# A change to a kernel

A Trainium2 kernel in raw Bass. Each change is traced through the code before it is run; then its result is given, and at the end why.

## The inputs

The reference program's inputs, by name, type and shape:

~~~text
L0_attn_x: float32 [1, 2048, 128]
L0_attn_W_disp: float32 [128, 256]
L0_attn_W_val: float32 [128, 128]
L0_attn_rel_pos_emb: float32 [64, 16]
L0_attn_W_strain: float32 [16, 16]
L0_attn_W_pos: float32 [16, 16]
L0_attn_W_bond: float32 [16, 1]
L0_attn_W_dmg: float32 [16, 16]
L0_attn_b_dmg: float32 [16]
L0_attn_W_dmg_out: float32 [16, 1]
L0_attn_b_dmg_out: float32 [1]
L0_attn_W_cproj: float32 [128, 128]
L0_ffn_m1: float32 [128, 64]
L0_ffn_m2: float32 [64, 8, 64]
L0_ffn_mb: float32 [8, 64]
L0_ffn_w1: float32 [128, 8, 64]
L0_ffn_w2: float32 [64, 8, 128]
L0_ffn_b2: float32 [128]
L1_attn_in_proj_w: float32 [512, 128]
L1_attn_out_proj_w: float32 [128, 256]
L1_attn_conv_w_f: float32 [256, 4]
L1_attn_conv_b_f: float32 [256]
L1_attn_x_proj_w_f: float32 [40, 256]
L1_attn_dt_proj_w_f: float32 [256, 8]
L1_attn_dt_proj_b_f: float32 [256]
L1_attn_A_log_f: float32 [256, 16]
L1_attn_D_f: float32 [256]
L1_attn_conv_w_r: float32 [256, 4]
L1_attn_conv_b_r: float32 [256]
L1_attn_x_proj_w_r: float32 [40, 256]
L1_attn_dt_proj_w_r: float32 [256, 8]
L1_attn_dt_proj_b_r: float32 [256]
L1_attn_A_log_r: float32 [256, 16]
L1_attn_D_r: float32 [256]
L1_ffn_Wg: float32 [128, 128]
L1_ffn_bg: float32 [128]
L1_ffn_We: float32 [8, 128, 128]
L1_ffn_be: float32 [8, 128]
L2_attn_in_proj_w: float32 [384, 128]
L2_attn_in_proj_b: float32 [384]
L2_attn_out_proj_w: float32 [128, 128]
L2_attn_out_proj_b: float32 [128]
L2_attn_Qp_w: float32 [64, 128]
L2_attn_Qp_b: float32 [64]
L2_attn_Kp_w: float32 [64, 128]
L2_attn_Kp_b: float32 [64]
L2_attn_Vp_w: float32 [128, 128]
L2_attn_Vp_b: float32 [128]
L2_attn_lam: float32 []
L2_attn_ff1_w: float32 [512, 128]
L2_attn_ff1_b: float32 [512]
L2_attn_ff2_w: float32 [128, 512]
L2_attn_ff2_b: float32 [128]
L2_attn_ln1_g: float32 [128]
L2_attn_ln1_b: float32 [128]
L2_attn_ln2_g: float32 [128]
L2_attn_ln2_b: float32 [128]
L2_ffn_w1_w: float32 [512, 128]
L2_ffn_w1_s: float32 [512]
L2_ffn_w2_w: float32 [512, 128]
L2_ffn_w2_s: float32 [512]
L2_ffn_h1_w: float32 [512, 512]
L2_ffn_h1_s: float32 [512]
L2_ffn_h2_w: float32 [512, 512]
L2_ffn_h2_s: float32 [512]
L2_ffn_w3_w: float32 [128, 512]
L2_ffn_w3_s: float32 [128]
L3_attn_w_qkv: float32 [384, 128]
L3_attn_w_o: float32 [128, 128]
L3_ffn_w_gate: int32 [384, 128]
L3_ffn_w_up: int32 [384, 128]
L3_ffn_w_down: int32 [128, 384]
~~~

## The kernel

This version passes the check below. Parts that the changes do not touch are left out, as marked.

~~~python
from contextlib import ExitStack
import concourse.bass as bass
from concourse import mybir
P = 128
T = 2048
TB = T // P
C = 128
CH = 512
NCH = T // CH
F32 = mybir.dt.float32
BF16 = mybir.dt.bfloat16
I32 = mybir.dt.int32
ALU = mybir.AluOpType
ACT = mybir.ActivationFunctionType
AX = mybir.AxisListType.X
# ... lines 16 to 18 left out
        self.eng, self.sem, self.n, self.base = eng, sem, 0, 0
# ... lines 20 to 32 left out
    def sb(self, name, shape, dt=F32):
        return self.ctx.enter_context(self.nc.sbuf_tensor(f"{self.tag}_{name}", shape, dt))
    def sem(self, name):
        return self.ctx.enter_context(self.nc.semaphore(f"{self.tag}_{name}"))
# ... lines 37 to 40 left out
    g.X = r.sb("x", [P, TB, C])
    g.hT = r.sb("hT", [C, T])
    g.ident = r.sb("ident", [P, P])
    g.ones = r.sb("ones", [P, P])
    g.eps = r.sb("eps", [P, 1])
    g.ps = ctx.enter_context(nc.psum_tensor("ps", [P, 8 * CH], F32))
# ... lines 47 to 62 left out
def layernorm_transpose(nc, g, tag, load=None, src=None, affine=None, natural=None, transposed=True):
    src = g.X if src is None else src
    with ExitStack() as ctx:
# ... lines 66 to 73 left out
        steps, var_ready, std_ready = r.sem("steps"), r.sem("var_ready"), r.sem("std_ready")
# ... lines 75 to 78 left out
        with nc.Block() as block:
# ... lines 80 to 85 left out
            def _(dve):
# ... lines 87 to 90 left out
                for b in range(TB):
                    last = dve.bn_aggr(mv[:, b, :], st[:, b, :])
# ... lines 93 to 103 left out
                for b in range(0, TB, 2):
                    ins = dve.tensor_scalar(xn[:, b, :], src[:, b, :], mv[:, b, 0:1], rs[:, b:b + 1], ALU.subtract, ALU.mult)
# ... lines 106 to 126 left out
            def _(pe):
                for b in range(TB if transposed else 0):
                    pe.wait_ge(norm_ready if b % 2 == 0 or affine is not None else norm_act, b // 2 + 1 if affine is None else TB // 2)
                    last = pe.transpose(g.ps[:, b * P:(b + 1) * P], xn[:, b, :], g.ident[:, :])
                    if b % 4 == 3:
                        last.then_inc(tr_ready, 1)
def bond_attention(nc, g, I):
    NH, HS, BD, W = 16, 8, 16, 64
    HH = P // BD
# ... lines 136 to 146 left out
    with ExitStack() as ctx:
# ... lines 148 to 259 left out
        L = r.sb("logits", [P, 2 * GPP, CH])
        E = r.sb("exps", [P, 4, W, HH])
        mx = r.sb("maxima", [P, 4, HH])
# ... lines 263 to 272 left out
        maxd, expd = r.sem("max_done"), r.sem("exp_done")
# ... lines 274 to 295 left out
        with nc.Block() as block:
# ... lines 297 to 393 left out
            def _(dve):
# ... lines 395 to 414 left out
                def logits(gi):
                    p = gi // GPP
                    if p >= 2 and gi % GPP == 0:
                        dve.wait_ge(filled, use("l", p - 2, LB - 1) + 1)
                    dve.wait_ge(tanh_done, gi + 1)
                    dve.wait_ge(reduced, TPG * (gi + 1))
                    dve.scalar_tensor_tensor(L[:, gi % (2 * GPP), :], th[:, gi % 2, :], -5.0, bank(3), ALU.mult,
                                             ALU.add).then_inc(logit_done, 1)
# ... lines 423 to 483 left out
                for s in range(NT):
# ... lines 485 to 496 left out
                    for c in range(4):
                        d = 16 * dg + 4 * c + n
                        ins = dve.scalar_tensor_tensor(out[:, c, :], src[:, c, :], pos[:, d:d + 1], bank(1), ALU.add, ALU.subtract)
# ... lines 500 to 521 left out
            def _(act):
                def exps(p):
                    act.wait_ge(emptied, use("l", p, LB - 1) + 1)
                    act.activation(E[:, :, :, :], E[:, :, :, :], ACT.Exp).then_inc(expd, 1)
                def a_of_t_sbuf(p):
# ... lines 527 to 530 left out
                    act.activation(atb[:, p % 2, :], A[:, hf, 0, PAD + q * CH:PAD + (q + 1) * CH], ACT.Identity,
                                   bias=nbd[:, :]).then_inc(atb_ready, 1)
# ... lines 533 to 550 left out
            def _(sp):
                sp.wait_ge(band_zeroed, 16 * 8)
                for p in range(NPH):
                    sp.wait_ge(expd, p + 1)
# ... lines 555 to 557 left out
                    for s in range(2):
                        dst = bass.AP(band.tensor, (p % 2 * 4 * P + s * W) * UB * HH + HH,
                                      [[(UB + 1) * HH, W], [P * UB * HH, 4], [1, W * HH]])
                        sp.dma_start(dst, E[s * W:(s + 1) * W, :, :, :].rearrange("p b d h -> p b (d h)")).then_inc(written, 16)
# ... lines 562 to 568 left out
def masked_ffn(nc, g, I):
    D1, D2, DL = 8, 64, 64
    DF = D1 * D2
    KC = DF // P
    with ExitStack() as ctx:
# ... lines 574 to 579 left out
        pri = r.sb("pri", [P, D2])
        lr = r.sb("lr", [DL + 1, T])
        def load(sp, s):
# ... lines 583 to 587 left out
            sp.dma_start(b2[:, :], I["L0_ffn_b2"].rearrange("(a c) -> a c", a=1).broadcast_to([P, C])).then_inc(s, 16)
            return 6
        layernorm_transpose(nc, g, "ln1", load)
        mx = r.sb("mx", [P, 2, D1])
        px = r.sb("px", [P, 2, D1])
        eq = r.sb("eq", [P, 2, DF])
        pr = r.sb("pr", [P, 2, DF])
        mid = r.sb("mid", [P, 2, DF])
        midT = r.sb("midT", [P, 2, DF])
        lr_ps, lr_sb, const, steps = r.sem("lr_in_psum"), r.sem("lr_copied"), r.sem("const_ready"), r.sem("steps")
        lgt, up, hot, tied, act_ready = r.sem("logits_in_psum"), r.sem("mid_in_psum"), r.sem("equal_found"), r.sem("priority_ready"), r.sem("mid_masked")
        tr, mt, yps, xad, eqd = r.sem("mid_transposed"), r.sem("midT_copied"), r.sem("y_in_psum"), r.sem("x_added"), r.sem("logits_read")
        xb = r.sem("x_biased")
        with nc.Block() as block:
            @block.gpsimd
            def _(pool):
                pool.iota(pri[:, :], [[-1, D2]], base=D2, channel_multiplier=0, allow_small_or_imprecise_dtypes=True).then_inc(const, 1)
                pool.tensor_tensor(g.X[:, :, :], g.X[:, :, :], b2[:, :].unsqueeze(1).broadcast_to([P, TB, C]), ALU.add).then_inc(xb, 1)
                pool.wait_ge(const, 2)
                for b in range(TB):
                    pool.wait_ge(hot, b + 1)
                    if b >= 2:
                        pool.wait_ge(act_ready, b - 1)
                    pool.tensor_tensor(pr[:, b % 2, :].rearrange("p (x y) -> p x y", x=D1), eq[:, b % 2, :].rearrange("p (x y) -> p x y", x=D1),
                                       pri[:, :].unsqueeze(1).broadcast_to([P, D1, D2]), ALU.mult).then_inc(tied, 1)
            @block.tensor
            def _(pe):
# ... lines 615 to 618 left out
                pe.wait_ge(const, 2)
                def logits(b):
                    if b >= 2:
                        pe.wait_ge(eqd, b - 1)
                    pe.matmul(g.ps[:, (b % 2) * CH:(b % 2 + 1) * CH], lr[:, b * P:(b + 1) * P], m2[:, :], start=True, stop=True).then_inc(lgt, 1)
                def middle(b):
                    if b >= 2:
                        pe.wait_ge(act_ready, b - 1)
                    pe.matmul(g.ps[:, (2 + b % 2) * CH:(3 + b % 2) * CH], g.hT[:, b * P:(b + 1) * P], w1[:, :], start=True, stop=True).then_inc(up, 1)
# ... lines 628 to 634 left out
                def last(b):
                    pe.wait_ge(mt, b + 1)
                    if b >= 2:
                        pe.wait_ge(xad, b - 1)
# ... lines 639 to 654 left out
            def _(act):
                act.wait_ge(lr_ps, 1)
                act.copy(lr[0:DL, :], g.ps[0:DL, 0:T]).then_inc(lr_sb, 1)
                for b in range(TB):
# ... lines 659 to 661 left out
                    act.copy(midT[:, b % 2, :], g.ps[:, (4 + b % 2) * CH:(5 + b % 2) * CH]).then_inc(mt, 1)
            @block.vector
            def _(dve):
                step = Steps(dve, steps)
                dve.memset(lr[DL:DL + 1, :], 1.0).then_inc(const, 1)
                grp = lambda ap: ap.rearrange("p (x y) -> p x y", x=D1)
                def mask(b):
                    lg = grp(g.ps[:, (b % 2) * CH:(b % 2 + 1) * CH])
                    dve.wait_ge(lgt, b + 1)
                    step(dve.tensor_reduce(mx[:, b % 2, :], lg, AX, ALU.max))
                    if b >= 2:
                        dve.wait_ge(tied, b - 1)
                    ins = dve.tensor_tensor(grp(eq[:, b % 2, :]), lg, mx[:, b % 2, :].unsqueeze(2).broadcast_to([P, D1, D2]), ALU.is_equal)
                    step(ins)
                    dve.nop().then_inc(hot, 1)
                    dve.nop().then_inc(eqd, 1)
# ... lines 678 to 687 left out
                def finish(b):
                    dve.wait_ge(yps, b + 1)
                    dve.tensor_tensor(g.X[:, b, :], g.X[:, b, :], g.ps[:, (6 + b % 2) * CH:(6 + b % 2) * CH + C], ALU.add).then_inc(xad, 1)
# ... lines 691 to 699 left out
def mamba(nc, g, I):
# ... lines 701 to 705 left out
    with ExitStack() as ctx:
# ... lines 707 to 740 left out
        with ExitStack() as ctx1:
# ... lines 742 to 748 left out
            ed, ud, ld_, steps, asteps, dtd = r1.sem("exp_done"), r1.sem("u_done"), r1.sem("ln_done"), r1.sem("steps"), r1.sem("act_steps"), r1.sem("dt_done")
            aready, stored = r1.sem("a_exp"), r1.sem("bc_stored")
            with nc.Block() as block:
# ... lines 752 to 758 left out
                def _(pe):
                    for h in range(HV):
                        for q in range(NCH):
                            mm = pe.matmul(g.ps[:, h * T + q * CH:h * T + (q + 1) * CH], win[:, h * P:(h + 1) * P],
                                           g.hT[:, q * CH:(q + 1) * CH], start=True, stop=True)
                        mm.then_inc(xps, 1)
                    pe.wait_ge(xcp, 2)
                    for i in range(2):
# ... lines 767 to 769 left out
                        for q in range(NCH):
# ... lines 771 to 775 left out
                        for h in range(HV):
                            for q in range(NCH):
# ... lines 778 to 781 left out
                def _(act):
                    act.activation(Al[:, :, :, :], Al[:, :, :, :], ACT.Exp).then_inc(aready, 1)
                    for h in range(HV):
                        act.wait_ge(xps, h + 1)
                        act.copy(xi[:, h, PADT:PADT + T], g.ps[:, h * T:(h + 1) * T]).then_inc(xcp, 1)
                    def copy_rows(i):
# ... lines 788 to 791 left out
                        act.copy(x3[:, :], g.ps[0:NB + R, 0:T]).then_inc(bccp, 1)
# ... lines 793 to 797 left out
                    for i in range(2):
                        for h in range(HV):
# ... lines 800 to 803 left out
                            act.activation(dtx[:, i, h, :], g.ps[:, h * T:(h + 1) * T], ACT.Relu, bias=bdt[:, i, h:h + 1]).then_inc(asteps, 1)
                            act.activation(e[:, h, :], g.ps[:, h * T:(h + 1) * T], ACT.Abs, bias=bdt[:, i, h:h + 1]).then_inc(vcp, 1)
                        for h in range(HV):
                            act.wait_ge(vcp, HV * i + h + 1)
                            act.activation(e[:, h, :], e[:, h, :], ACT.Exp, scale=-1.0).then_inc(ed, 1)
# ... lines 809 to 814 left out
                def _(dve):
                    step = Steps(dve, steps)
# ... lines 817 to 820 left out
                    for n in range(2 * HV):
# ... lines 822 to 825 left out
                        for k in range(1, KW):
                            ins = dve.scalar_tensor_tensor(xc[:, i, h, :], xi[:, h, at[k]:at[k] + T], cw[:, i, h, k:k + 1], xc[:, i, h, :],
                                                           ALU.mult, ALU.add)
                            if k < KW - 1:
                                step(ins)
                        ins.then_inc(convd, 1)
                    for i in range(2):
# ... lines 833 to 835 left out
                        for h in range(HV):
# ... lines 837 to 839 left out
                            step(dve.scalar_tensor_tensor(u[:, h, :], u[:, h, :], 1.0, e[:, h, :], ALU.subtract, ALU.subtract))
                            step(dve.tensor_tensor(dt[:, i, h, :], dt[:, i, h, :], u[:, h, :], ALU.subtract))
# ... lines 842 to 852 left out
        with ExitStack() as ctx2:
# ... lines 854 to 864 left out
            accd, y_read, s1 = r2.sem("accumulated"), r2.sem("y_read"), r2.sem("steps")
# ... lines 866 to 881 left out
            with nc.Block() as block:
                @block.sync
                def _(sp):
                    for k in range(M // HV):
                        gr, i, half, n, h = place(HV * k)
                        at = slice(half * TH, (half + 1) * TH)
                        if k >= NBS:
                            sp.wait_ge(dbd, HV * (k - NBS + 1))
                        sp.dma_start(Bs[:, k % NBS, :], bcd[i, n, at].unsqueeze(0).broadcast_to([P, TH])).then_inc(b_loaded[k % NBS], 16)
                        if k >= NCS:
                            wait_weighed(sp, HV * (k - NCS + 1))
                        sp.dma_start(Cs[:, k % NCS, :], bcd[i, NS + n, at].unsqueeze(0).broadcast_to([P, TH])).then_inc(c_loaded[k % NCS], 16)
# ... lines 894 to 916 left out
                def _(act):
                    for m in range(M):
# ... lines 919 to 923 left out
                        act.activation(hpair(m), dt[:, i, h, half * TH:(half + 1) * TH], ACT.Exp,
                                       scale=Al[:, i, h, n:n + 1]).then_inc(dad, 1)
                @block.tensor
                def _(pe):
                    for m in range(M):
# ... lines 929 to 935 left out
                        for q in range(2):
                            mm = pe.matmul(g.ps[:, (4 + 2 * h + q) * CH:(5 + 2 * h + q) * CH], g.ident[:, :],
# ... lines 938 to 940 left out
                def _(dve):
                    step = Steps(dve, s1)
                    def scan(m):
                        gr, i, half, n, h = place(m)
                        view = slice(None, None, -1) if i else slice(None)
# ... lines 946 to 965 left out
                    def gather(gr):
                        _, i, half, _, _ = place(gr * SPG)
                        at = slice(half * TH, (half + 1) * TH)
# ... lines 969 to 982 left out
                            weigh(m)
                        if m % SPG == HV - 1 and m > SPG:
                            gather(m // SPG - 1)
                    gather(NG - 1)
        with ExitStack() as ctx3:
            r3 = Room(nc, ctx3, "l1o")
            sz = r3.sb("sz", [P, HV, T])
            zps, szd, gd, yps, xad = r3.sem("z_in_psum"), r3.sem("silu_done"), r3.sem("gated"), r3.sem("y_in_psum"), r3.sem("x_added")
            with nc.Block() as block:
                @block.tensor
                def _(pe):
                    for h in range(HV):
                        for q in range(NCH):
                            pe.matmul(g.ps[:, h * T + q * CH:h * T + (q + 1) * CH], win[:, DI + h * P:DI + (h + 1) * P],
                                      g.hT[:, q * CH:(q + 1) * CH], start=True, stop=True).then_inc(zps, 1)
                    for b in range(TB):
                        pe.wait_ge(gd, HV * NCH)
                        pe.wait_ge(szd, HV * NCH)
                        if b >= 2:
                            pe.wait_ge(xad, b - 1)
                        for h in range(HV):
                            mm = pe.matmul(g.ps[:, (b % 2) * CH:(b % 2) * CH + C], U[:, h, b * P:(b + 1) * P], wout[:, h, :],
                                           start=(h == 0), stop=(h == HV - 1))
                        mm.then_inc(yps, 1)
                @block.scalar
                def _(act):
                    for n in range(HV * NCH):
                        act.wait_ge(zps, n + 1)
                        h, q = divmod(n, NCH)
                        act.activation(sz[:, h, q * CH:(q + 1) * CH], g.ps[:, n * CH:(n + 1) * CH], ACT.Silu).then_inc(szd, 1)
                @block.vector
                def _(dve):
                    for n in range(HV * NCH):
                        h, q = divmod(n, NCH)
                        dve.wait_ge(szd, n + 1)
                        dve.tensor_tensor(U[:, h, q * CH:(q + 1) * CH], U[:, h, q * CH:(q + 1) * CH], sz[:, h, q * CH:(q + 1) * CH],
                                          ALU.mult).then_inc(gd, 1)
                    for b in range(TB):
                        dve.wait_ge(yps, b + 1)
# ... lines 1022 to 1129 stand in the diff
G4 = NH // 4
QC = 1024
NQ = T // QC
SEG = TB * 4
NSEG = G4 * NQ
NPT, NST = 8, 3
ACC = NST * QC
HB = TB // 2
def head_prepare(nc, g, ctx, tag, wqkv, bias, q_scale, k_scale, early):
    BOUND = 40.0
    r = Room(nc, ctx, tag)
    hd = Shared()
    Qs = hd.Qs = r.sb("Qs", [KR, NQ, 4, QC], BF16)
    Ks = hd.Ks = r.sb("Ks", [KR, 2, 4, T], BF16)
    Va = hd.Va = r.sb("Va", [P, TB, NH, HS + 1])
    hd.q_in = q_in = [r.sem("q_stacked0"), r.sem("q_stacked1")]
    hd.k_in = k_in = [r.sem("k_stacked0"), r.sem("k_stacked1")]
    hd.QIN, hd.KIN = QIN, KIN = 16 * (9 + 1), 16 * 9
    hd.sums = nc.dram_tensor(f"{tag}_sums", [NH, HS + 1, T], F32, kind="Internal").ap()
    parts = nc.dram_tensor(f"{tag}_parts", [2, 3, P, T], BF16, kind="Internal").ap()
    mparts = nc.dram_tensor(f"{tag}_mparts", [3, NH, T], BF16, kind="Internal").ap()
    def rows_of(sp, i, hg, dst, cols, sem):
        heads = slice(hg * 4 * HS, (hg + 1) * 4 * HS)
        for a in range(3):
            for b in range(3):
                rows = slice((3 * a + b) * HS, (3 * a + b + 1) * HS)
                sp.dma_start(dst[rows], parts[i, (a, b)[i], heads, cols].rearrange("(h e) t -> e h t", e=HS)).then_inc(sem, 16)
    def stack_q(sp, hg, qc, sem, guard=True):
        cols = slice(qc * QC, (qc + 1) * QC)
        rows_of(sp, 0, hg, Qs[:, qc, :, :], cols, sem)
        if guard:
            sp.dma_start(Qs[PR:KR, qc, :, :], mparts[:, hg * 4:hg * 4 + 4, cols]).then_inc(sem, 16)
    def stack_k(sp, hg, slot, sem):
        rows_of(sp, 1, hg, Ks[:, slot, :, :], slice(0, T), sem)
    def stack_next(sp, seg):
        hg, qc = divmod(seg, NQ)
        if hg + 1 < G4:
            stack_q(sp, hg + 1, qc, q_in[qc])
        if qc == NQ - 1 and hg + 2 < G4:
            stack_k(sp, hg + 2, hg % 2, k_in[hg % 2])
# ... lines 1170 to 1176 left out
    with ExitStack() as ctxg:
# ... lines 1178 to 1181 left out
        def split_guard(dve, step, split):
            for p_ in range(3):
                step(dve.tensor_copy(mp[:, p_, :], mT[:, :]))
                if p_ < 2:
                    step(dve.tensor_tensor(mT[:, :], mT[:, :], mp[:, p_, :], ALU.subtract))
            dve.sem_inc(split, 1)
# ... lines 1188 to 1192 left out
        with ExitStack() as ctx1:
            r1 = Room(nc, ctx1, tag + "p")
            f32 = r1.sb("f32", [P, 2, T])
            pt = r1.sb("pt", [P, 2 * NCH, 3, CH], BF16)
# ... lines 1197 to 1201 left out
            qps, qcp, steps, split, stored = r1.sem("qk_in_psum"), r1.sem("qk_copied"), r1.sem("steps"), r1.sem("split"), [r1.sem("parts_stored0"), r1.sem("parts_stored1")]
# ... lines 1203 to 1205 left out
            with nc.Block() as block:
# ... lines 1207 to 1216 left out
                def _(pe):
                    for i in range(2):
                        for q in range(NCH):
                            mm = pe.matmul(g.ps[:, i * T + q * CH:i * T + (q + 1) * CH], wqkv[:, i, :], g.hT[:, q * CH:(q + 1) * CH],
# ... lines 1221 to 1223 left out
                    for i in (1, 2):
# ... lines 1225 to 1227 left out
                        for q in range(NCH):
                            mm = pe.matmul(g.ps[0:NH, T + q * CH:T + (q + 1) * CH], sel[:, :], sq[:, q * CH:(q + 1) * CH], start=True, stop=True)
                        mm.then_inc(nps, 1)
                    for b in range(TB):
                        mm = pe.matmul(g.ps[:, b * P:(b + 1) * P], g.hT[:, b * P:(b + 1) * P], wqkv[:, 2, :], start=True, stop=True)
                    mm.then_inc(vps, 1)
                    pe.wait_ge(und, 2)
                    pe.matmul(g.ps[0:1, T:T + NH], kmax[:, 1:2], g.ident[0:NH, 0:NH], start=True, stop=True).then_inc(ups, 1)
                @block.scalar
                def _(act):
                    for i, s in enumerate((q_scale, k_scale)):
                        act.wait_ge(qps, i + 1)
                        b = 0.0 if bias is None else bias[i]
                        act.activation(f32[:, i, :], g.ps[:, i * T:(i + 1) * T], ACT.Identity, bias=b, scale=s).then_inc(qcp, 1)
                    for n, (i, s) in enumerate(((1, k_scale), (0, q_scale))):
                        if n:
                            act.wait_ge(nps, 1)
                        b = 0.0 if bias is None else bias[i]
                        act.activation(sq[:, :], g.ps[:, i * T:(i + 1) * T], ACT.Square, bias=b, scale=s).then_inc(squared, 1)
                    act.wait_ge(nps, 2)
                    act.activation(mT[:, :], g.ps[0:NH, T:2 * T], ACT.Sqrt, scale=kmax[:, 0:1]).then_inc(und, 1)
                @block.vector
                def _(dve):
                    step = Steps(dve, steps)
                    dve.memset(onesb[:, :], 1.0).then_inc(onesd, 1)
                    step(dve.memset(Va[:, :, :, :], 1.0))
                    for i in range(2):
                        dve.wait_ge(qcp, i + 1)
                        for q in range(NCH):
                            cols = slice(q * CH, (q + 1) * CH)
                            m = i * NCH + q
                            for p_ in range(3):
                                step(dve.tensor_copy(pt[:, m, p_, :], f32[:, i, cols]))
                                if p_ < 2:
                                    step(dve.tensor_tensor(f32[:, i, cols], f32[:, i, cols], pt[:, m, p_, :], ALU.subtract))
                            dve.nop().then_inc(split, 1)
                        if i == 0:
                            dve.wait_ge(nps, 1)
                            dve.tensor_reduce(kmax[:, 0:1], g.ps[0:NH, T:2 * T], AX, ALU.max).then_inc(kmd, 1)
                    dve.wait_ge(und, 1)
                    step(dve.tensor_reduce(kmax[:, 1:2], mT[:, :], AX, ALU.max))
                    step(dve.tensor_scalar(mT[:, :], mT[:, :], -1.0, None, ALU.mult))
                    dve.sem_inc(und, 1)
                    dve.wait_ge(ups, 1)
                    step(dve.tensor_reduce(umax[:, NH:NH + 1], g.ps[0:1, T:T + NH], AX, ALU.max))
# ... lines 1273 to 1277 left out
                    if bias is None:
                        dve.tensor_copy(vdst, vsrc).then_inc(vcp, 1)
                    else:
                        for b in range(TB):
                            ins = dve.tensor_tensor(Va[:, b, :, 0:HS], g.ps[:, b * P:(b + 1) * P].rearrange("p (h e) -> p h e", e=HS),
                                                    bias[2].rearrange("p (h e) -> p h e", e=HS), ALU.add)
                        ins.then_inc(vcp, 1)
                @block.sync
                def _(sp):
                    sp.wait_ge(onesd, 1)
                    sp.dma_start(Ks[PR:KR, :, :, :].rearrange("p s h t -> p (s h) t"),
                                 onesb[:, :].unsqueeze(1).broadcast_to([3, 2 * 4 * NCH, CH])).then_inc(ones_in, 16)
                    for m in range(2 * NCH):
                        i, q = divmod(m, NCH)
# ... lines 1292 to 1294 left out
                    for i in range(2):
                        sp.wait_ge(stored[i], 16 * 3 * NCH)
# ... lines 1297 to 1302 left out
        with ExitStack() as ctx2:
            r2 = Room(nc, ctx2, tag + "m")
            mx = r2.sb("mx", [P, NH, TB])
            sps, mxd, tr, steps, split, mst = r2.sem("scores_in_psum"), r2.sem("max_done"), r2.sem("max_transposed"), r2.sem("steps"), r2.sem("split"), r2.sem("max_stored")
            gstk = r2.sem("group_stacked")
            GROUP = 16 * 9 * (NQ + 1)
            HB = TB // NQ
            with nc.Block() as block:
                @block.tensor
                def _(pe):
                    flag = pe.value_load(over[0:1, 0:1], min_val=0, max_val=1)
                    with pe.If(flag > 0):
                        for h in range(NH):
                            if h % 4 == 0:
                                pe.wait_ge(gstk, GROUP * (h // 4 + 1))
                            for qc in range(NQ):
                                with pe.Fori(0, HB // 2) as j:
                                    for k in range(2):
                                        pe.wait_ge(mxd, j * 2 + (h * TB + qc * HB + k + 1))
                                        for q in range(NCH):
# ... lines 1323 to 1326 left out
                        for b in range(TB):
                            mm = pe.transpose(g.ps[0:NH, b * P:(b + 1) * P], mx[:, :, b], g.ident[:, :])
                        mm.then_inc(tr, 1)
                @block.vector
                def _(dve):
                    flag = dve.value_load(over[0:1, 0:1], min_val=0, max_val=1)
                    with dve.If(flag > 0):
                        dve.sem_inc(mxd, 2)
                        for h in range(NH):
                            with dve.Fori(0, TB // 2) as j:
                                for k in range(2):
                                    dve.wait_ge(sps, j * 2 + (h * TB + k + 1))
                                    dve.tensor_reduce(mx[:, h, bass.ds(j * 2 + k, 1)], g.ps[:, k * T:(k + 1) * T], AX, ALU.max, negate=True).then_inc(mxd, 1)
                        dve.wait_ge(tr, 1)
                        step = Steps(dve, steps)
# ... lines 1342 to 1363 left out
def head_scores(pe, g, hd, pT, sps, expd, n, j):
# ... lines 1365 to 1368 left out
    if turn >= NST:
        pe.wait_ge(expd, turn - NST + 1)
# ... lines 1371 to 1375 left out
        mm = pe.matmul(g.ps[:, slot * QC + c * CH:slot * QC + (c + 1) * CH], hd.Ks[:, hg % 2, j, kt * P:(kt + 1) * P],
                       hd.Qs[:, qc, j, c * CH:(c + 1) * CH], start=True, stop=True)
    mm.then_inc(sps, 1)
def head_values(pe, g, hd, pT, expd, accr, pvd, n, c):
    seg, kt = divmod(n, TB)
    hg = seg // NQ
    if c == 0:
        pe.wait_ge(expd, 4 * n + 4)
# ... lines 1384 to 1386 left out
        mm = pe.matmul(g.ps[32 * j:32 * j + HS + 1, ACC + c * CH:ACC + (c + 1) * CH],
                       hd.Va[:, kt, hg * 4 + j, :], pT[:, (4 * n + j) % NPT, c * CH:(c + 1) * CH],
                       start=(kt == 0), stop=(kt == TB - 1))
# ... lines 1390 to 1399 left out
def head_exps(act, g, pT, sps, expd, pvd, first, last):
    for n in range(first * TB, last * TB):
        for j in range(4):
# ... lines 1403 to 1407 left out
            act.activation(pT[:, turn % NPT, :], g.ps[:, slot * QC:(slot + 1) * QC], ACT.Exp).then_inc(expd, 1)
def head_attention(nc, g, tag, wqkv, bias, q_scale, k_scale, out_scale, OT):
    with ExitStack() as ctx:
# ... lines 1411 to 1416 left out
        sps, expd, accr = r3.sem("scores_in_psum"), r3.sem("exp_done"), [r3.sem("acc_read0"), r3.sem("acc_read1")]
        pvd = [r3.sem("pv_done0"), r3.sem("pv_done1")]
        steps, azero, kept, back = r3.sem("steps"), r3.sem("acc_zeroed"), r3.sem("sums_stored"), [r3.sem("sums_loaded0"), r3.sem("sums_loaded1")]
        with nc.Block() as block:
# ... lines 1421 to 1425 left out
            def _(sp):
                hd.stack_first(sp)
                for seg in range(NSEG):
                    hg, qc = divmod(seg, NQ)
                    sp.wait_ge(expd, (seg + 1) * SEG)
# ... lines 1431 to 1439 left out
                    sp.dma_start(den[rows, qc, :], sums[hg * 4:hg * 4 + 4, HS:HS + 1, cols].broadcast_to([4, HS, QC])).then_inc(back[seg % 2], 16)
# ... lines 1441 to 1462 left out
def find_cut(dve, step, E, kk, R, drain):
# ... lines 1464 to 1467 left out
    for b in range(NB):
        for k in range(2):
            ins = dve.bn_stats(st[:, b, k, :], E[:, b, k * (T // 2):(k + 1) * (T // 2):2])
    step(ins)
    for b in range(NB):
        ins = dve.bn_aggr(mv[:, b, :], st[:, b, :, :].rearrange("p k s -> p (k s)"))
# ... lines 1474 to 1517 left out
def find_rest(dve, step, E, R, found, kept, drain):
# ... lines 1519 to 1522 left out
    for b in range(HB):
# ... lines 1524 to 1528 left out
        if b:
            dve.sem_inc(found, 1)
# ... lines 1531 to 1535 left out
    dve.sem_inc(found, 1)
def keep_by_bisection(dve, step, E, kk, room, kept):
# ... lines 1538 to 1567 left out
    dve.sem_inc(kept, HB)
def dual_attention(nc, g, I):
# ... lines 1570 to 1573 left out
    with ExitStack() as ctx:
# ... lines 1575 to 1579 left out
        with ExitStack() as ctxh:
# ... lines 1581 to 1592 left out
            def load(sp, s):
                sp.dma_start(w[:, :, :].rearrange("c i o -> c (i o)"), I["L2_attn_in_proj_wT"]).then_inc(s, 16)
                sp.dma_start(bqk[:, :], I["L2_attn_in_proj_b"][0:2 * C].rearrange("(i p) -> p i", p=P), allow_slow_non_contiguous=True).then_inc(s, 16)
                sp.dma_start(bv[:, :], I["L2_attn_in_proj_b"][2 * C:3 * C].rearrange("(a c) -> a c", a=1).broadcast_to([P, C])).then_inc(s, 16)
                sp.dma_start(bp[:, 0:1], I["L2_attn_Qp_b"].rearrange("(p a) -> p a", a=1), allow_slow_non_contiguous=True).then_inc(s, 16)
                sp.dma_start(bp[:, 1:2], I["L2_attn_Kp_b"].rearrange("(p a) -> p a", a=1), allow_slow_non_contiguous=True).then_inc(s, 16)
                sp.dma_start(lam[:, 0:1], I["L2_attn_lam"].rearrange("(p a) -> p a", a=1).broadcast_to([P, 1]), allow_slow_non_contiguous=True).then_inc(s, 16)
# ... lines 1600 to 1623 left out
            E = rs.sb("E", [P, HB, T])
            mx = rs.sb("mx", [P, HB])
            ssum = rs.sb("ssum", [P, HB])
            S = Shared()
# ... lines 1628 to 1633 left out
            hps, expd, accr = he.sem("scores_in_psum"), he.sem("exp_done"), [he.sem("acc_read0"), he.sem("acc_read1")]
            pvd, kept_o = [he.sem("pv_done0"), he.sem("pv_done1")], he.sem("sums_stored")
            for half in range(2):
                blocks = range(half * HB, (half + 1) * HB)
                with ExitStack() as ctx2:
# ... lines 1639 to 1645 left out
                    with nc.Block() as block:
# ... lines 1647 to 1680 left out
                        def _(act):
# ... lines 1682 to 1685 left out
                            for b in range(HB):
                                act.wait_ge(mxd, b + 1)
                                side = (b + 1) % 2
                                act.activation(E[:, b, :], g.ps[:, side * T:(side + 1) * T], ACT.Exp, bias=mx[:, b:b + 1],
                                               accum_out=S.Z[:, b:b + 1]).then_inc(exd, 1)
# ... lines 1691 to 1707 left out
                with ExitStack() as ctx3:
# ... lines 1709 to 1716 left out
                    steps, fsteps, gsteps, kept, found = r3.sem("steps"), r3.sem("fast_steps"), r3.sem("general_steps"), r3.sem("rows_kept"), r3.sem("rest_found")
# ... lines 1718 to 1775 left out
                with ExitStack() as ctx4:
# ... lines 1777 to 1785 left out
                    vin, summed, steps, fin = r4.sem("v_loaded"), r4.sem("rows_summed"), r4.sem("steps"), r4.sem("sparse_done")
                    tr, pcp, ops, ocp, otr = r4.sem("p_transposed"), r4.sem("p_copied"), r4.sem("values_done"), r4.sem("values_copied"), r4.sem("values_transposed")
                    oin, divided, yps = r4.sem("sums_loaded"), r4.sem("divided"), r4.sem("y_in_psum")
                    NT = HQ * TB
                    with nc.Block() as block:
# ... lines 1791 to 1855 left out
                        def _(dve):
# ... lines 1857 to 1861 left out
                            def share(q):
# ... lines 1863 to 1868 left out
                                for j in range(4):
                                    b = half * HB + 4 * q + j
                                    ins = dve.scalar_tensor_tensor(dense[:, b, :], g.ps[:, (6 + q) * CH + j * P:(6 + q) * CH + (j + 1) * P],
# ... lines 1872 to 1875 left out
                            if half:
                                for q in range(NCH):
                                    dve.wait_ge(yps, q + 1)
                                    part = dense[:, 4 * q:4 * q + 4, :]
# ... lines 1880 to 1889 left out
        with ExitStack() as ctx4:
# ... lines 1891 to 1893 left out
            add, fps, rel, yps, yd = r4.sem("src_added"), r4.sem("ff_in_psum"), r4.sem("relu_done"), r4.sem("y_in_psum"), r4.sem("y_done")
# ... lines 1895 to 1932 left out
def ternary_ffn(nc, g, I):
    H = 512
    K = H // P
    with ExitStack() as ctx:
# ... lines 1937 to 1959 left out
        zps, gel = r.sem("hidden_in_psum"), r.sem("gelu_done")
        yps, ysc, xad = r.sem("y_in_psum"), r.sem("y_scaled"), r.sem("x_added")
        N1 = K * NCH
        with nc.Block() as block:
# ... lines 1964 to 1999 left out
            def _(act):
# ... lines 2001 to 2005 left out
                for i in range(2 * N1):
# ... lines 2007 to 2011 left out
                    act.activation(dst[:, m, q * CH:(q + 1) * CH], g.ps[:, (4 + i % 4) * CH:(5 + i % 4) * CH], ACT.Gelu,
                                   scale=sc[:, 2 + layer, m:m + 1]).then_inc(gel, 1)
# ... lines 2014 to 2027 left out
def int8_ffn(nc, g, I):
# ... lines 2029 to 2032 left out
    with ExitStack() as ctx:
# ... lines 2034 to 2048 left out
        yps, xad = r.sem("y_in_psum"), r.sem("x_added")
# ... lines 2050 to 2093 left out
def plain_attention(nc, g, I):
    S = T
# ... lines 2096 to 2107 left out
        yps, xad = r.sem("y_in_psum"), r.sem("x_added")
# ... lines 2109 to 2135 left out
def build_program(nc, I, out, layers=LAYERS):
# ... lines 2137 to 2168 left out
    I = {k[3:]: nc.dram_tensor(k, a.shape, mybir.dt.from_np(a.dtype), kind="ExternalInput").ap() for k, a in arrays.items()}
# ... lines 2170 to 2173 left out
~~~

## The check

Each version is built for the chip and then run in the instruction-level simulator with its race detector on. The run must end, and the outputs must be finite and agree with the reference within bounds. A version can fail by a data race, a semaphore race, a deadlock, NaN or inf, wrong values, a read of memory that it has not written, or a refusal by the build. The simulator fills memory that was never written with NaN and refuses most reads of bytes that still belong to an earlier tile.

## Change 1, to the kernel above

~~~diff
--- before.py
+++ after.py
@@ -1022,108 +1022,173 @@
                         dve.tensor_tensor(g.X[:, b, :], g.X[:, b, :], g.ps[:, (b % 2) * CH:(b % 2) * CH + C], ALU.add).then_inc(xad, 1)
 def gated_experts(nc, g, I):
     E = 8
+    ROUND = 12582912.0
     with ExitStack() as ctx:
         r = Room(nc, ctx, "l1f")
         wg = r.sb("wg", [C, C])
-        bg = r.sb("bg", [P, C])
+        bg = r.sb("bg", [1, C])
         we = r.sb("we", [C, E, C])
         be = r.sb("be", [E, C])
         pri = r.sb("pri", [P, C])
         def load(sp, s):
             sp.dma_start(wg[:, :], I["L1_ffn_Wg"]).then_inc(s, 16)
-            sp.dma_start(bg[:, :], I["L1_ffn_bg"].rearrange("(a c) -> a c", a=1).broadcast_to([P, C])).then_inc(s, 16)
+            sp.dma_start(bg[:, :], I["L1_ffn_bg"].rearrange("(a c) -> a c", a=1)).then_inc(s, 16)
             sp.dma_start(we[:, :, :], I["L1_ffn_We"].rearrange("e d f -> d e f")).then_inc(s, 16)
             sp.dma_start(be[:, :], I["L1_ffn_be"]).then_inc(s, 16)
             return 4
         layernorm_transpose(nc, g, "ln3", load)
-        lg = r.sb("lg", [P, TB, C])
-        ex = r.sb("ex", [P, TB, C])
-        eq = r.sb("eq", [P, TB, C])
+        ex = r.sb("ex", [P, C])
+        eq = r.sb("eq", [P, 4, C])
         mx = r.sb("mx", [P, TB])
+        nmx = r.sb("minus_mx", [P, TB])
+        se = r.sb("sum_of_exps", [P, TB])
         pr = r.sb("prob", [P, TB])
-        px = r.sb("px", [P, TB])
+        px = r.sb("px", [P, 4])
+        fl = r.sb("whole_eighths", [P, 4])
         oh = r.sb("oh", [P, TB, E])
-        ohT = r.sb("ohT", [E, TB, P])
-        acc = r.sb("acc", [P, 2, C])
+        ohT = r.sb("ohT", [E, 2, CH])
+        acc = r.sb("acc", [P, 2, 4, C])
+        o = r.sb("o", [P, 2, C])
         z = r.sb("z", [P, 2, E, C])
         y = r.sb("y", [P, 2, C])
-        const, steps, lps, sub, expd, hot = r.sem("const_ready"), r.sem("steps"), r.sem("logits_in_psum"), r.sem("max_subtracted"), r.sem("exp_done"), r.sem("expert_known")
-        otr, ocp, zps, zrd, bps, bcp = r.sem("onehot_transposed"), r.sem("onehot_copied"), r.sem("z_in_psum"), r.sem("z_read"), r.sem("bias_in_psum"), r.sem("bias_copied")
+        const, steps, lps, sub, expd, hot = r.sem("const_ready"), r.sem("steps"), r.sem("logits_in_psum"), r.sem("max_negated"), r.sem("exp_done"), r.sem("expert_known")
+        otr, ocp, zps, bps, bcp = r.sem("onehot_transposed"), r.sem("onehot_copied"), r.sem("z_in_psum"), r.sem("bias_in_psum"), r.sem("bias_copied")
+        zrd = [r.sem("z_masked_by_vector"), r.sem("z_masked_by_scalar")]
         xad, yd, probd, psteps = r.sem("x_added"), r.sem("chosen_done"), r.sem("prob_ready"), r.sem("pool_steps")
+        def logits_at(b):
+            q = b // 4
+            return g.ps[:, (q % 2) * CH + (b % 4) * C:(q % 2) * CH + (b % 4 + 1) * C]
+        def z_at(b):
+            return 4 * CH + (b % 2) * 2 * CH
         with nc.Block() as block:
             @block.gpsimd
             def _(pool):
                 psteps_ = Steps(pool, psteps)
                 pool.iota(pri[:, :], [[-1, C]], base=C, channel_multiplier=0, allow_small_or_imprecise_dtypes=True).then_inc(const, 1)
-                pool.wait_ge(probd, 1)
                 for b in range(TB):
                     pool.wait_ge(yd, b + 1)
-                    pool.wait_ge(bcp, b + 1)
-                    psteps_(pool.tensor_tensor(acc[:, b % 2, :], acc[:, b % 2, :], y[:, b % 2, :], ALU.add))
-                    psteps_(pool.tensor_scalar(acc[:, b % 2, :], acc[:, b % 2, :], 0.0, pr[:, b:b + 1], ALU.max, ALU.mult))
-                    pool.tensor_tensor(g.X[:, b, :], g.X[:, b, :], acc[:, b % 2, :], ALU.add).then_inc(xad, 1)
+                    pool.wait_ge(bcp, b // 4 + 1)
+                    pool.wait_ge(probd, b // 4 + 1)
+                    psteps_(pool.tensor_tensor(o[:, b % 2, :], acc[:, b // 4 % 2, b % 4, :], y[:, b % 2, :], ALU.add))
+                    psteps_(pool.tensor_scalar(o[:, b % 2, :], o[:, b % 2, :], 0.0, pr[:, b:b + 1], ALU.max, ALU.mult))
+                    pool.tensor_tensor(g.X[:, b, :], g.X[:, b, :], o[:, b % 2, :], ALU.add).then_inc(xad, 1)
             @block.tensor
             def _(pe):
-                for b in range(TB):
-                    mm = pe.matmul(g.ps[:, b * P:(b + 1) * P], g.hT[:, b * P:(b + 1) * P], wg[:, :], start=True, stop=True)
-                    if b % 4 == 3:
-                        mm.then_inc(lps, 1)
-                pe.wait_ge(hot, 1)
-                for b in range(TB):
-                    mm = pe.transpose(g.ps[0:E, T + b * P:T + (b + 1) * P], oh[:, b, :], g.ident[:, :])
-                mm.then_inc(otr, 1)
-                pe.wait_ge(ocp, 1)
-                for b in range(TB):
-                    o = (b % 2) * 2 * CH
+                def logits(q):
+                    if q >= 2:
+                        pe.wait_ge(hot, q - 1)
+                        pe.wait_ge(expd, 4 * (q - 1))
+                    for b in range(4 * q, 4 * q + 4):
+                        pe.matmul(logits_at(b), g.hT[:, b * P:(b + 1) * P], wg[:, :], start=True, stop=False)
+                        mm = pe.matmul(logits_at(b), g.ones[0:1, :], bg[:, :], start=False, stop=True)
+                    mm.then_inc(lps, 1)
+                def experts(b):
                     if b >= 2:
-                        pe.wait_ge(zrd, b - 1)
-                        pe.wait_ge(bcp, b - 1)
-                    pe.matmul(g.ps[:, (4 + b % 2) * CH:(4 + b % 2) * CH + C], ohT[:, b, :], be[:, :], start=True, stop=True).then_inc(bps, 1)
+                        pe.wait_ge(zrd[b % 2], b // 2)
                     for k in range(2):
-                        mm = pe.matmul(g.ps[:, o + k * CH:o + (k + 1) * CH], g.hT[:, b * P:(b + 1) * P],
+                        mm = pe.matmul(g.ps[:, z_at(b) + k * CH:z_at(b) + (k + 1) * CH], g.hT[:, b * P:(b + 1) * P],
                                        we[:, 4 * k:4 * k + 4, :].rearrange("d e f -> d (e f)"), start=True, stop=True)
                     mm.then_inc(zps, 1)
+                def bias(q):
+                    pe.wait_ge(hot, q + 1)
+                    if q:
+                        pe.wait_ge(ocp, q)
+                    for b in range(4):
+                        mm = pe.transpose(g.ps[0:E, 2 * CH + b * P:2 * CH + (b + 1) * P], oh[:, 4 * q + b, :], g.ident[:, :])
+                    mm.then_inc(otr, 1)
+                    pe.wait_ge(ocp, q + 1)
+                    if q:
+                        pe.wait_ge(bcp, q)
+                    for b in range(4):
+                        mm = pe.matmul(g.ps[:, 3 * CH + b * C:3 * CH + (b + 1) * C], ohT[:, q % 2, b * P:(b + 1) * P], be[:, :],
+                                       start=True, stop=True)
+                    mm.then_inc(bps, 1)
+                logits(0)
+                logits(1)
+                experts(0)
+                experts(1)
+                for q in range(NCH):
+                    bias(q)
+                    if q + 2 < NCH:
+                        logits(q + 2)
+                    for b in range(4 * q + 2, min(4 * q + 6, TB)):
+                        experts(b)
             @block.scalar
             def _(act):
-                act.wait_ge(sub, 1)
-                act.activation(ex[:, :, :], lg[:, :, :], ACT.Exp).then_inc(expd, 1)
-                act.wait_ge(otr, 1)
-                act.copy(ohT[:, :, :].rearrange("e b t -> e (b t)"), g.ps[0:E, T:2 * T]).then_inc(ocp, 1)
-                for b in range(TB):
-                    act.wait_ge(bps, b + 1)
+                def exps(q):
+                    act.wait_ge(sub, q + 1)
+                    for b in range(4 * q, 4 * q + 4):
+                        act.activation(ex[:, :], logits_at(b), ACT.Exp, bias=nmx[:, b:b + 1], accum_out=se[:, b:b + 1]).then_inc(expd, 1)
+                def bias_copies(q):
+                    act.wait_ge(otr, q + 1)
+                    if q >= 2:
+                        act.wait_ge(bps, q - 1)
+                    act.copy(ohT[:, q % 2, :], g.ps[0:E, 2 * CH:3 * CH]).then_inc(ocp, 1)
+                    act.wait_ge(bps, q + 1)
+                    if q >= 2:
+                        act.wait_ge(xad, 4 * (q - 1))
+                    act.copy(acc[:, q % 2, :, :].rearrange("p b c -> p (b c)"), g.ps[:, 3 * CH:4 * CH]).then_inc(bcp, 1)
+                def mask(b):
+                    act.wait_ge(zps, b + 1)
+                    act.wait_ge(hot, b // 4 + 1)
                     if b >= 2:
-                        act.wait_ge(xad, b - 1)
-                    act.copy(acc[:, b % 2, :], g.ps[:, (4 + b % 2) * CH:(4 + b % 2) * CH + C]).then_inc(bcp, 1)
+                        act.wait_ge(yd, b - 1)
+                    for e in range(E):
+                        ins = act.activation(z[:, 1, e, :], g.ps[:, z_at(b) + e * C:z_at(b) + (e + 1) * C], ACT.Copy, scale=oh[:, b, e:e + 1])
+                    ins.then_inc(zrd[1], 1)
+                exps(0)
+                for q in range(NCH):
+                    bias_copies(q)
+                    if q + 1 < NCH:
+                        exps(q + 1)
+                    mask(4 * q + 1)
+                    mask(4 * q + 3)
             @block.vector
             def _(dve):
                 step = Steps(dve, steps)
-                for q in range(NCH):
+                def gate(q):
+                    part = slice(4 * q, 4 * q + 4)
                     dve.wait_ge(lps, q + 1)
-                    last = dve.tensor_tensor(lg[:, 4 * q:4 * q + 4, :], g.ps[:, q * CH:(q + 1) * CH].rearrange("p (b c) -> p b c", c=C),
-                                             bg[:, :].unsqueeze(1).broadcast_to([P, 4, C]), ALU.add)
-                step(last)
-                bc = lambda v: v.unsqueeze(2).broadcast_to([P, TB, C])
-                step(dve.tensor_reduce(mx[:, :], lg[:, :, :], AX, ALU.max))
-                step(dve.tensor_tensor(eq[:, :, :], lg[:, :, :], bc(mx[:, :]), ALU.is_equal))
-                dve.tensor_tensor(lg[:, :, :], lg[:, :, :], bc(mx[:, :]), ALU.subtract).then_inc(sub, 1)
-                dve.wait_ge(const, 1)
-                step(dve.tensor_tensor(eq[:, :, :], eq[:, :, :], pri[:, :].unsqueeze(1).broadcast_to([P, TB, C]), ALU.mult))
-                step(dve.tensor_reduce(px[:, :], eq[:, :, :], AX, ALU.max))
-                step(dve.tensor_tensor(eq[:, :, :], eq[:, :, :], bc(px[:, :]), ALU.is_equal))
-                dve.tensor_reduce(oh[:, :, :], eq[:, :, :].rearrange("p b (a e) -> p b e a", e=E), AX, ALU.add).then_inc(hot, 1)
-                dve.wait_ge(expd, 1)
-                step(dve.tensor_reduce(pr[:, :], ex[:, :, :], AX, ALU.add))
-                step(dve.reciprocal(pr[:, :], pr[:, :]))
-                dve.sem_inc(probd, 1)
-                for b in range(TB):
-                    o = (b % 2) * 2 * CH
-                    dve.wait_ge(zps, b + 1)
-                    dve.tensor_tensor(z[:, b % 2, :, :], g.ps[:, o:o + 2 * CH].rearrange("p (e f) -> p e f", e=E),
-                                      oh[:, b, :].unsqueeze(2).broadcast_to([P, E, C]), ALU.mult).then_inc(zrd, 1)
-                    dve.wait_ge(zrd, b + 1)
+                    step(dve.tensor_reduce(mx[:, part], g.ps[:, (q % 2) * CH:(q % 2 + 1) * CH].rearrange("p (b c) -> p b c", c=C), AX, ALU.max))
+                    dve.tensor_scalar(nmx[:, part], mx[:, part], -1.0, None, ALU.mult).then_inc(sub, 1)
+                    if q == 0:
+                        dve.wait_ge(const, 1)
+                    for b in range(4):
+                        last = dve.scalar_tensor_tensor(eq[:, b, :], logits_at(4 * q + b), mx[:, 4 * q + b:4 * q + b + 1], pri[:, :],
+                                                        ALU.is_equal, ALU.mult)
+                    step(last)
+                    step(dve.tensor_reduce(px[:, :], eq[:, :, :], AX, ALU.max))
+                    step(dve.tensor_scalar(fl[:, :], px[:, :], -0.125, C / 8 - 0.4375, ALU.mult, ALU.add))
+                    step(dve.tensor_scalar(fl[:, :], fl[:, :], ROUND, None, ALU.add))
+                    step(dve.tensor_scalar(fl[:, :], fl[:, :], ROUND, None, ALU.subtract))
+                    step(dve.scalar_tensor_tensor(px[:, :], fl[:, :], 8.0, px[:, :], ALU.mult, ALU.add))
+                    dve.tensor_tensor(oh[:, part, :], pri[:, 0:E].unsqueeze(1).broadcast_to([P, 4, E]), px[:, :].unsqueeze(2).broadcast_to([P, 4, E]),
+                                      ALU.is_equal).then_inc(hot, 1)
+                    dve.wait_ge(hot, q + 1)
+                def probability(q):
+                    part = slice(4 * q, 4 * q + 4)
+                    dve.wait_ge(expd, 4 * q + 4)
+                    dve.reciprocal(pr[:, part], se[:, part]).then_inc(probd, 1)
+                def choose(b):
+                    k = b % 2
+                    if k == 0:
+                        dve.wait_ge(zps, b + 1)
+                        dve.tensor_tensor(z[:, 0, :, :], g.ps[:, z_at(b):z_at(b) + 2 * CH].rearrange("p (e f) -> p e f", e=E),
+                                          oh[:, b, :].unsqueeze(2).broadcast_to([P, E, C]), ALU.mult).then_inc(zrd[0], 1)
+                    dve.wait_ge(zrd[k], b // 2 + 1)
+                    step(dve.tensor_tensor(z[:, k, 0:4, :], z[:, k, 0:4, :], z[:, k, 4:8, :], ALU.add))
+                    step(dve.tensor_tensor(z[:, k, 0:2, :], z[:, k, 0:2, :], z[:, k, 2:4, :], ALU.add))
                     if b >= 2:
                         dve.wait_ge(xad, b - 1)
-                    dve.tensor_reduce(y[:, b % 2, :], z[:, b % 2, :, :].rearrange("p e f -> p f e"), AX, ALU.add).then_inc(yd, 1)
+                    dve.tensor_tensor(y[:, k, :], z[:, k, 0, :], z[:, k, 1, :], ALU.add).then_inc(yd, 1)
+                    dve.wait_ge(yd, b + 1)
+                gate(0)
+                for q in range(NCH):
+                    if q + 1 < NCH:
+                        gate(q + 1)
+                    probability(q)
+                    for b in range(4 * q, 4 * q + 4):
+                        choose(b)
 NH, HS = 16, 8
 PR = 9 * HS
 KR = PR + 3
~~~

### Trace

1. Hunks in order.
- Inputs: `ROUND` is added. `bg` shrinks to `[1, C]` and its DMA loses the broadcast; `load` still returns 4.
- Buffers: `lg` is dropped. `ex` and `eq` shrink. `nmx`, `se`, `fl` and `o` are new. `ohT` becomes `[E, 2, CH]` and `acc` `[P, 2, 4, C]`.
- Semaphores: `zrd` becomes a pair.
- PSUM: logits in banks 0/1, one-hot transposes in bank 2, bias in bank 3, z in banks 4-5 (even b) and 6-7 (odd b).
- Pool: waits on `bcp` and `probd` per group of four, and works in `o`.
- PE: `logits`, `experts` and `bias`, interleaved.
- ACT: `exps`, `bias_copies`, and `mask` for odd b.
- DVE: `gate`, `probability`, `choose`.

2. Space. `lg`, `ex`, `eq` each took 8 KiB per partition. Now `ex` is 512 bytes, `eq` 2 KiB, `ohT` 4 KiB instead of 8, `acc` 4 KiB instead of 1, `o` 1 KiB. The total shrinks.

3. Bias through PE. `pe.matmul(logits_at(b), g.ones[0:1, :], bg[:, :], start=False, stop=True)` has K=1, stationary `[1,128]`, moving `[1,128]`, both at partition 0. Could the next block's `start=True` in the same bank damage block b? By the Trainium skill's PSUM page it clears bits over the 2 KiB bank but not data. Block b's second matmul has already been issued, and matmuls complete in order. Four sequential groups are sound. The fill of `g.ones` is left out; its name says ones.

4. Logits reuse. `logits(2)` writes bank 0 after `hot >= 1` and `expd >= 4`. `hot` comes from the last instruction of gate(0), after its PSUM reads; `expd` 4 is the last of exps(0). `logits(3)` asks for 2 and 8. Both readers are covered.

5. Who reads bank q%2 at once? gate(q) increments `sub` and then runs `scalar_tensor_tensor(eq[:, b, :], logits_at(4 * q + b), ...)`. ACT, released by `sub`, reads the same bank in `ex`'s activation. These are two reads with no write, so no value depends on order as a data race would. The skill's PSUM page nevertheless counts ScalarE read against VectorE read on one bank and quadrant as a collision on silicon. Whether the simulator reports two reads is not shown. This stays an open risk.

6. Gate arithmetic. `pri[j] = 128 - j`. `px` is the largest `pri` among equal maxima, so 128 - idx for the first maximum. `fl = -0.125*px + 15.5625 = idx/8 - 0.4375`. For idx 0 this is -0.4375, giving 0; for 7 it is 0.4375, giving 0; for 127 it is 15.4375, giving 15. Adding and subtracting 12582912 (1.5·2^23) rounds to the integer in fp32. Then `8*fl + px = 128 - idx % 8`, compared with `pri[:, 0:E] = 128 - e`. That is the expert the old `(a e)` fold selected. Every dependent operation passes through `step`; `oh` is followed by `wait_ge(hot, q + 1)`.

7. Probability. The exponent is `logit - max` through `bias=nmx`, and `se` column b is its sum. `probability(q)` waits for `expd >= 4q+4`, and 1/sum equals the old value. Pool waits for `probd >= b // 4 + 1`: at b=4 it asks 2, incremented once per q.

8. `ex[:, :]` is rewritten by each activation with no wait. Is it a fault? Nothing reads `ex`, and all writers are on ScalarE, a strict FIFO queue. Only a detector that flags same-engine overwrites would object; no printed line settles that. A second, smaller risk.

9. z slots. PE `experts(2)` needs `zrd[0] >= 1`, from DVE's choose(0) multiply; `experts(3)` needs `zrd[1] >= 1`, from the last of mask(1)'s eight activations; `experts(15)` needs `zrd[1] >= 7`, from mask(13). ACT mask(3) rewrites `z[:, 1]` after `yd >= 2`, so choose(1) has finished. DVE choose(1) reads it after `zrd[1] >= 1`. choose(2) rewrites `z[:, 0]` after the waits in choose(0) and choose(1). At e=7, `z_at + 7*C` ends exactly at two banks.

10. Mask operands. `ACT.Copy` with `scale=oh[:, b, e:e + 1]` is a `[P,1]` scale from SBUF and a PSUM input; the skill's ScalarE page allows per-partition pointer scale. `act.wait_ge(hot, b // 4 + 1)` covers `oh`. Multiplication by 0 or 1 gives the old z, and pairwise adds leave one nonzero term.

11. Bias path. `bias(q)` transposes into bank 2 after `ocp >= q`, so ACT's previous read is done. ACT rewrites `ohT` slot 0 at q=2 after `bps >= 1`, so bias(0)'s matmuls are done. Bank 3 is rewritten after `bcp >= q`. `acc` slot 0 at q=2 waits for `xad >= 4`, meaning blocks 0-3 are consumed. Pool reads `acc[:, b // 4 % 2, b % 4, :]` after `bcp >= b // 4 + 1`. Pool's `o` slot returns at b+2, after b+1's two stepped waits, and each core keeps its own partitions.

12. Deadlock, first trips. PE runs logits 0, 1, experts 0, 1 without waits. gate(0) and gate(1) get `lps` 1, 2; exps(0) gives `expd` 4. bias(0) gets `hot` 1 and `ocp` 1; ACT's next wait, `bps` 1, comes from PE. logits(2) passes. experts(3) needs mask(1), behind exps(1), which needs only gate(1). experts(4) needs choose(2): `xad >= 1`, with Pool needing `yd` 1, `bcp` 1, `probd` 1, all present. experts(5) needs mask(3): `zps` 4 and `yd` 2, present.

13. Middle and end. bias(1) needs ACT's bias_copies(1) after mask(3): free. gate(2) needs `lps` 3, already given. experts(6) needs choose(4), behind `expd` 8. experts(7) needs mask(5), behind exps(2) and `sub` 3, from gate(2). experts(8) needs choose(6), `xad >= 5`, with Pool at b=4 needing `bcp` 2: ACT's second copy precedes mask(5). bias(2) follows mask(7), which needs `zps` 8 and `yd` 6. gate(3) has `lps` 4. experts 10-13 repeat the shape, bias(3) needs `hot` 4, and experts 14, 15 need `zrd[0] >= 7` (choose 12) and `zrd[1] >= 7`. No cycle.

14. Semaphores. `zrd[0]` is incremented only by DVE and `zrd[1]` only by ACT; `yd`, `hot`, `sub`, `expd`, `bcp`, `xad` each have one incrementing engine. No wait can be met by a different mix. `y[:, k]` is rewritten after `xad >= b - 1`.

15. Weighing. Values, deadlock and reuse close. The remaining risks are the read-read bank sharing of step 5 and the unsynchronised overwrite of `ex` in step 8, either of which would be B. The riskiest new access is ACT's write of `z[:, 1]` against DVE's in-place adds, closed by `act.wait_ge(yd, b - 1)`. The forecast is a pass.

Verdict before the run: it passes the check (chance of passing: 74 in 100).

### Result

The version failed with a data race.

~~~text
PsumBankConflict: PSUM bank conflict (core 0): Activation READ(ps) and the earlier DVE READ(ps) both use PSUM bank 0, partitions 0-31, and nothing orders them: the earlier instruction is DVE instruction #1407 and engine Activation is only synchronized with DVE instructions through #1403.
Prior Instruction I-9599 : DVE TensorScalarPtr out=[dt.float32@l1f_eq_set+384:[[512, 128], [1, 128]]] in=[dt.float32@ps_set+384:[[4096, 128], [1, 128]], dt.float32@l1f_mx_set+3:[[16, 128], [1, 1]], dt.float32@l1f_pri_set:[[128, 128], [1, 128]]] op0=AluOpType.is_equal reverse0=False op1=AluOpType.mult reverse1=False apply_transpose=False is_tensor_scalar_addr=False is_scalar_tensor_tensor=True is_tensor_tensor_scan=False negate_second_output=False  update:S[l1f_steps]++1
Current Instruction I-9463 : ACT Activation wait:S[l1f_max_negated]>=1 out=[dt.float32@l1f_ex_set:[[128, 128], [1, 128]], dt.float32@l1f_sum_of_exps_set:[[16, 128], [1, 1]]] in=[dt.float32@ps_set:[[4096, 128], [1, 128]], dt.float32@l1f_minus_mx_set:[[16, 128], [1, 1]], 1, 0] func=ActivationFunctionType.Exp  update:S[l1f_exp_done]++1
~~~

## Trying a fix

Step 5 found it: ACT's Exp on `ps`, released by `l1f_max_negated` >= 1 (DVE #1403), shares bank 0 with DVE's is_equal read at `ps+384` (#1407). `exps` must wait until all four `eq` reads are done; `hot` already guarantees that and bank 0 needs no second signal.

~~~diff
--- before.py
+++ after.py
@@ -1118,4 +1118,5 @@
                 def exps(q):
                     act.wait_ge(sub, q + 1)
+                    act.wait_ge(hot, q + 1)
                     for b in range(4 * q, 4 * q + 4):
                         act.activation(ex[:, :], logits_at(b), ACT.Exp, bias=nmx[:, b:b + 1], accum_out=se[:, b:b + 1]).then_inc(expd, 1)
~~~

`hot` q + 1 follows `step(last)`, so every read of bank q % 2 in `gate(q)` precedes the Exp; `gate(q + 1)` reads the other bank. No cycle arises, since `gate` needs only `lps` and `const`, and `logits(q + 2)` waits for gates and exps already reached. Each `hot` increment follows a DVE wait on the previous one. Banks 2 to 7 have one reader each. The unsynchronised overwrite of `ex` from step 8 was hidden by this failure and remains the main risk. Chance of passing: 80 in 100.

The patched version failed with a data race.

~~~text
RaceCondition: Single-core race (core 0)
WRITE(l1f_ex) without proper synchronization with prior op WRITE(l1f_ex) which is Activation instruction #527, but this WRITE is only synchronized with Activation instructions through #526.
Prior Instruction I-9464 : ACT Activation wait:S[l1f_expert_known]>=1 out=[dt.float32@l1f_ex_set:[[128, 128], [1, 128]], dt.float32@l1f_sum_of_exps_set:[[16, 128], [1, 1]]] in=[dt.float32@ps_set:[[4096, 128], [1, 128]], dt.float32@l1f_minus_mx_set:[[16, 128], [1, 1]], 1, 0] func=ActivationFunctionType.Exp  update:S[l1f_exp_done]++1
Current Instruction I-9465 : ACT Activation out=[dt.float32@l1f_ex_set:[[128, 128], [1, 128]], dt.float32@l1f_sum_of_exps_set+1:[[16, 128], [1, 1]]] in=[dt.float32@ps_set+128:[[4096, 128], [1, 128]], dt.float32@l1f_minus_mx_set+1:[[16, 128], [1, 1]], 1, 0] func=ActivationFunctionType.Exp  update:S[l1f_exp_done]++1
~~~

### A second try, on top of the first

The first fault is gone: the Exp that now waits for `l1f_expert_known` >= 1 ran without a bank conflict, and the fault of step 8, which the first one hid, shows. The Exp of block 0 (#527) and the Exp of block 1 both write all of `l1f_ex`. The second carries no wait, and ACT is synchronized only through #526, so its queue order does not count as completion. The change shrank `ex` from one tensor written once to `[P, C]`, rewritten in `exps` for each b. A repair that keeps `ex` at one slot has to order each activation after the completion of the previous one. Before block b, `expd` has received exactly b increments, all from these activations, so a wait for b suffices, also across calls of `exps`. Giving `ex` more slots would only move the overwrite unless it had all 16. Other reused buffers, `ohT`, `acc`, `z`, `o` and `y`, already have waits.

~~~diff
--- before.py
+++ after.py
@@ -1120,4 +1120,6 @@
                     act.wait_ge(hot, q + 1)
                     for b in range(4 * q, 4 * q + 4):
+                        if b:
+                            act.wait_ge(expd, b)
                         act.activation(ex[:, :], logits_at(b), ACT.Exp, bias=nmx[:, b:b + 1], accum_out=se[:, b:b + 1]).then_inc(expd, 1)
                 def bias_copies(q):
~~~

Block b waits for `expd` >= b, met by the b earlier activations on the same engine, so every overwrite of `ex` is ordered and no cycle can form. The counts seen by PE (4 and 8) and by `probability` (4q + 4) are unchanged, and no space is added. What remains is a fault later in the phase that both stops hid, such as the `mask` and `choose` exchange; the traced waits there hold, so a pass is likely. Chance of passing: 88 in 100.

The patched version passed the check.

The run confirms both cures: the `hot` wait removes the bank conflict, the `expd` waits the unordered writes of `ex`. The version was not run on a chip.

The `sub` wait is now redundant. Nothing reads `ex`, so the `expd` waits protect no value; they satisfy the checker's rule on overwrites.

"unless it had all 16" is false: with 8 slots, `logits(2)` waits for `expd` 4 before `exps(2)`. "needs only `lps` and `const`" omits `gate(2)`'s place behind `choose(3)`.

## Why change 1 failed

The skill's PSUM page decides the first fault: two engines on one bank and quadrant need an order, reads against reads included. Before the change DVE alone read the logits from PSUM, and ACT took `lg` from SBUF.

The second rule is the checker's: a write over an earlier ScalarE write must be ordered after its completion, here even with both on ScalarE. The old `ex` was written once.

A chip is at risk from the first: overlapping ScalarE and VectorE reads raised `PSUM_COLLISION` on 20 of 20 executes on trn2, mostly with wrong data. This kernel on a chip: not run.

The trace in hindsight. Step 5 found the exact pair but let it go. It wrote "two reads with no write, so no value depends on order", which the PSUM page it cites contradicts: colliding readers mostly get wrong data. It called the simulator's view "not shown"; the check counts such a pair as a data race. Step 15 turned this into a pass at 74.

Step 8 named the other fault and left it as a smaller risk. The first run stopped before it; the first try's run reported it. That nothing reads `ex` and that ScalarE is a FIFO queue did not satisfy the detector. The patched version waits on `expd` before each overwrite.

Steps 12 and 13 tie `experts(4)` and `experts(8)` to `xad >= 1` and `xad >= 5`. In `choose`, `zrd[0]` is incremented before that block's `xad` wait. `experts(4)` therefore needs no `xad` wait, and `experts(8)` only the `xad >= 4` of `choose(5)`. No cycle arises either way.

To carry over. When a change lets ScalarE read a PSUM bank directly, check that waits order that read against every VectorE access of the same bank and quadrant, earlier or later, reads included, and not only against the production of its bias operand. When it shrinks an SBUF buffer that is then rewritten, check that a wait, direct or through another engine, or an explicit drain orders each write after the completion of the earlier one, even if ScalarE makes them all and nothing reads it.
